# A change to a kernel

A Trainium2 kernel in Tile for eight cores. Each change is traced through the code before it is run; then its result is given, and at the end why.

## The inputs

From the reference program:

~~~python
kernel_name = 'mk_flamingo_gated_d1_seqx_r8_244991'
~~~

The reference program's inputs, by name, type and shape, before any split over the cores:

~~~text
x: bfloat16 [2, 512, 128]
ctx_768: bfloat16 [2, 154, 96]
g_xattn: bfloat16 [1]
g_ffn: bfloat16 [1]
L0_xattn_Wq: bfloat16 [128, 128]
L0_xattn_bq: bfloat16 [128]
L0_xattn_Wk: bfloat16 [96, 128]
L0_xattn_bk: bfloat16 [128]
L0_xattn_Wv: bfloat16 [96, 128]
L0_xattn_bv: bfloat16 [128]
L0_xattn_Wo: bfloat16 [128, 128]
L0_xattn_bo: bfloat16 [128]
L0_ffn_gate_w: bfloat16 [128, 8]
L0_ffn_w1: bfloat16 [8, 128, 512]
L0_ffn_b1: bfloat16 [8, 512]
L0_ffn_w2: bfloat16 [8, 512, 128]
L0_ffn_b2: bfloat16 [8, 128]
~~~

## The kernel

This version passes the check below.

~~~python
from concourse import mybir
BF = mybir.dt.bfloat16
F16 = mybir.dt.float16
F32 = mybir.dt.float32
AF = mybir.ActivationFunctionType
OP = mybir.AluOpType
AX = mybir.AxisListType
ET = mybir.EngineType
def input_shard_spec():
    return {
        "x": ("core_a", ("core_b", "hbm"), None),
        "ctx_768": ("core_a", None, None),
    }
def kernel(tc, ins, outs):
    nc = tc.nc
    out = outs[0]
    pe, dve, act, pool, sp = nc.tensor, nc.vector, nc.scalar, nc.gpsimd, nc.sync
    with tc.sbuf_pool(name="sb", bufs=1) as sb, tc.psum_pool(name="ps", bufs=1) as ps:
        def S(shape, dt, name):
            return sb.tile(shape, dt, name=name)
        def P(shape, dt, name, bank):
            return ps.tile(shape, dt, name=name, offset=bank * 2048)
        ident = S([128, 128], BF, "ident")
        onesb = S([128, 128], BF, "onesb")
        cmat = S([128, 128], BF, "cmat")
        x_s = S([128, 128], BF, "x_s")
        c_s = S([77, 192], BF, "c_s")
        wk = S([97, 128], BF, "wk")
        wv = S([97, 128], BF, "wv")
        wq = S([128, 128], BF, "wq")
        wo = S([128, 128], BF, "wo")
        bq = S([128, 128], BF, "bq")
        tie = S([128, 8], BF, "tie")
        bo = S([128, 1], BF, "bo")
        gw = S([128, 8], BF, "gw")
        g2 = S([128, 2], BF, "g2")
        w1 = S([128, 8, 512], BF, "w1")
        w2 = S([128, 8, 4, 128], BF, "w2")
        b1z = S([128, 512], BF, "b1z")
        b2z = S([128, 128], BF, "b2z")
        eps = S([128, 1], F32, "eps")
        cT = S([97, 256], BF, "cT")
        Vm = S([128, 4, 160], F16, "Vm")
        Vr = S([128, 4, 32], F16, "Vr")
        OM = S([128, 160], F16, "OM")
        OR = S([128, 32], F16, "OR")
        ohP = S([128, 4, 32], F16, "ohP")
        mask = S([128, 4], F32, "mask")
        mr = S([128, 4], F32, "mr")
        mrd = S([128, 32], F32, "mrd")
        mh = S([128, 16], F32, "mh")
        w1_d = ins["L0_ffn_w1"].rearrange("e d h -> d e h")
        w2_d = ins["L0_ffn_w2"].rearrange("e (p c) d -> p e (c d)", c=4)
        Km = [S([128, 128], F16, f"Km{j}") for j in range(4)]
        Pm = [S([128, 4, 128], BF, f"Pm{j}") for j in range(5)]
        sc = float(8 ** -0.5)
        M = S([128, 264], F16, "M")
        KR = S([128, 16, 32], F16, "KR")
        with tc.manual_schedule(engines={ET.PE, ET.Activation, ET.DVE, ET.Pool, ET.SP}):
            act.preload_act_table_set("natural_log_exp_and_others")
            dve.memset(onesb[:], 1.0)
            dve.memset(bq[:], 0.0)
            sp.dma_start(out=x_s[:], in_=ins["x"][0, :, :])
            sp.dma_start(out=wq[:], in_=ins["L0_xattn_Wq"][:, :])
            sp.dma_start(out=c_s[:], in_=ins["ctx_768"][0, :, :].rearrange("(p t) d -> p (t d)", t=2))
            sp.dma_start(out=wk[0:96, :], in_=ins["L0_xattn_Wk"][:, :])
            sp.dma_start(out=wk[96:97, :], in_=ins["L0_xattn_bk"][:].unsqueeze(0))
            sp.dma_start(out=g2[:, 0:1], in_=ins["g_xattn"][:].unsqueeze(0).to_broadcast([128, 1]))
            sp.dma_start(out=g2[:, 1:2], in_=ins["g_ffn"][:].unsqueeze(0).to_broadcast([128, 1]))
            sp.dma_start(out=wv[0:96, :], in_=ins["L0_xattn_Wv"][:, :])
            sp.dma_start(out=wo[:], in_=ins["L0_xattn_Wo"][:, :])
            pool.affine_select(ident[:], onesb[:], pattern=[[-1, 128]], compare_op=OP.is_equal, fill=0.0, base=0, channel_multiplier=1)
            pool.dma_start(out=bq[0:1, :], in_=ins["L0_xattn_bq"][:].unsqueeze(0))
            pool.dma_start(out=wv[96:97, :], in_=ins["L0_xattn_bv"][:].unsqueeze(0))
            pool.memset(b1z[:], -1e30)
            pool.dma_start(out=gw[:], in_=ins["L0_ffn_gate_w"][:, :])
            pool.dma_start(out=bo[:], in_=ins["L0_xattn_bo"][:].unsqueeze(1))
            for g in range(4):
                (sp, pool)[g % 2].dma_start(out=b1z[34 * g : 34 * g + 2, :], in_=ins["L0_ffn_b1"][2 * g : 2 * g + 2, :])
            pool.memset(OR[:], 0.0)
            for g in range(4):
                pool.memset(OR[32 * g : 32 * g + 26, 8 * g : 8 * g + 8], 1.0)
            for e in range(8):
                pool.memset(tie[:, e : e + 1], -e * 2.0**-31)
            pool.memset(b2z[:], 0.0)
            pool.dma_start(out=b2z[0:8, :], in_=ins["L0_ffn_b2"][:, :])
            pool.memset(ohP[:], 0.0)
            for i in range(2):
                e = slice(4 * i, 4 * i + 4)
                sp.dma_start(out=w1[:, e, :], in_=w1_d[:, e, :])
                sp.dma_start(out=w2[:, e, :, :].rearrange("p e c d -> p e (c d)"), in_=w2_d[:, e, :])
            dve.memset(eps[:], 1e-5)
            dve.memset(cT[:], 0.0)
            dve.memset(cT[96:97, 0:128], 1.0)
            dve.memset(cT[96:97, 128:256].rearrange("p (g k) -> p g k", g=4)[:, :, 0:26], 1.0)
            dve.memset(Vm[:], 0.0)
            dve.memset(OM[:], 0.0)
            dve.memset(OM[:].rearrange("p (j f) -> p j f", f=40)[:, :, 0:8], 1.0)
            dve.tensor_reduce(mask[:], ident[:].rearrange("p (q j d) -> p j q d", q=4, j=4), AX.XY, OP.add)
            dve.tensor_reduce(mh[:], ident[:].rearrange("p (h d) -> p h d", h=16), AX.X, OP.add)
            dve.tensor_reduce(mr[:], ident[:].rearrange("p (r k) -> p r k", r=4), AX.X, OP.add)
            dve.tensor_copy(mrd[:].rearrange("p (r d) -> p r d", r=4), mr[:].unsqueeze(2).to_broadcast([128, 4, 8]))
            act.activation(cmat[:], ident[:], AF.Copy, bias=-1.0 / 128)
            act.activation(M[:, 0:128], ident[:], AF.Copy, bias=-1.0 / 128)
            act.activation(M[:, 136:264], ident[:], AF.Copy)
            def dummy(k, t):
                for _ in range(k):
                    pe.matmul(t, lhsT=onesb[:], rhs=onesb[:])
            def dummy_cols(k, t):
                for _ in range(k):
                    for q in range(4):
                        pe.matmul(t[32 * q : 32 * q + 32, :], lhsT=onesb[:, 0:32], rhs=onesb[:], skip_group_check=True)
            p_R = P([128, 4, 128], F32, "p_R", 4)
            p_d = p_R[:, 0, :]
            dummy(16, p_d)
            p_xT = P([128, 128], BF, "p_xT", 0)
            pe.transpose(p_xT[:], x_s[:], ident[:])
            st1 = S([128, 6], F32, "st1")
            ag1 = S([128, 2], F32, "ag1")
            dve.bn_stats(st1[:], x_s[:])
            dve.bn_aggr(ag1[:], st1[:])
            xT = S([128, 128], BF, "xT")
            act.activation(xT[:], p_xT[:], AF.Copy)
            p_cs = P([128, 128], F32, "p_cs", 3)
            dummy(2, p_d)
            pe.matmul(p_cs[:], lhsT=onesb[:], rhs=wq[:])
            ln1 = S([128, 1], F32, "ln1")
            rs1 = S([128, 1], F32, "rs1")
            act.activation(ln1[:], ag1[:, 1:2], AF.Ln, bias=eps[:])
            csm = S([128, 128], F32, "csm")
            dve.tensor_tensor(csm[:], p_cs[:], ag1[:, 0:1].to_broadcast([128, 128]), OP.mult)
            act.activation(rs1[:], ln1[:], AF.Exp, scale=-0.5)
            p_XW = P([128, 128], F32, "p_XW", 2)
            dummy(1, p_d)
            pe.matmul(p_XW[:], lhsT=xT[:], rhs=wq[:])
            p_cT = P([96, 160], BF, "p_cT", 1)
            pe.transpose(p_cT[:, 0:77], c_s[:, 0:96], ident[0:77, 0:77])
            pe.transpose(p_cT[:, 80:157], c_s[:, 96:192], ident[0:77, 0:77])
            XW = S([128, 128], F16, "XW")
            dve.tensor_tensor(XW[:], p_XW[:], csm[:], OP.subtract)
            dg1 = S([128, 128], F16, "dg1")
            dve.tensor_scalar(dg1[:], ident[:], rs1[:], None, OP.mult)
            ga = S([128, 2], F32, "ga")
            gsn = S([128, 2], F32, "gsn")
            gt = S([128, 2], F32, "gt")
            ge = S([128, 2], F32, "ge")
            gd = S([128, 2], F32, "gd")
            gr = S([128, 2], F32, "gr")
            gn = S([128, 2], F32, "gn")
            cTv = p_cT[:].rearrange("p (t k) -> p t k", t=2)
            act.activation(cT[0:96, 0:128].rearrange("p (t k) -> p t k", t=2), cTv[:, :, 0:64], AF.Copy)
            act.activation(
                cT[0:96, 128:256].rearrange("p (g k) -> p g k", g=4)[:, :, 0:26].rearrange("p g (t k) -> p g t k", t=2),
                cTv[:, :, 64:77].unsqueeze(1).to_broadcast([96, 4, 2, 13]),
                AF.Copy,
            )
            p_Q = P([128, 128], F32, "p_Q", 5)
            p_K = P([128, 160], F32, "p_K", 7)
            p_V = P([128, 256], F32, "p_V", 6)
            dummy(5, p_d)
            pe.matmul(p_K[:, 0:128], lhsT=wk[:], rhs=cT[:, 0:128], skip_group_check=True)
            pe.matmul(p_K[:, 128:160], lhsT=wk[:], rhs=cT[:, 128:160], skip_group_check=True)
            pe.matmul(p_Q[:], lhsT=bq[:], rhs=onesb[:], start=True, stop=False)
            pe.matmul(p_Q[:], lhsT=XW[:], rhs=dg1[:], start=False, stop=True)
            QT = S([128, 128], F16, "QT")
            act.activation(QT[:], p_Q[:], AF.Copy)
            def keys(j):
                dve.scalar_tensor_tensor(Km[j][:], p_K[:, 0:128], 1.0, mask[:, j : j + 1].to_broadcast([128, 128]), OP.mult, OP.mult)
            keys(0)
            keys(1)
            dve.scalar_tensor_tensor(ga[:], g2[:], -1.0, g2[:], OP.mult, OP.max)
            dve.tensor_scalar(gsn[:], g2[:], 0.0, 2.0, OP.is_ge, OP.mult)
            act.activation(ge[:], ga[:], AF.Exp, scale=-2.0)
            p_S = P([128, 4, 512], F32, "p_S", 0)
            def scores(j0):
                for j in (j0, j0 + 1):
                    for q in range(4):
                        s = slice(32 * q, 32 * q + 32)
                        pe.matmul(p_S[:, q, 128 * j : 128 * j + 128], lhsT=Km[j][s, 0:128], rhs=QT[s, :])
            p_Z = P([128, 128], F32, "p_Z", 6)
            def exp(j):
                if j < 4:
                    act.activation(Pm[j][:], p_S[:, :, 128 * j : 128 * j + 128], AF.Exp, scale=sc)
                else:
                    act.activation(Pm[4][:], p_R[:], AF.Exp, scale=sc)
            def values(j):
                if j < 4:
                    kw = dict(start=j == 0, stop=j == 3, skip_group_check=True)
                    for q in range(4):
                        s = slice(32 * q, 32 * q + 32)
                        pe.matmul(p_Z[s, :], lhsT=OM[:, 32 * j : 32 * j + 32], rhs=Pm[j][:, q, :], **kw)
                    for q in range(4):
                        s = slice(32 * q, 32 * q + 32)
                        pe.matmul(p_O[s, :], lhsT=Vm[:, q, 32 * j : 32 * j + 32], rhs=Pm[j][:, q, :], **kw)
                else:
                    kw = dict(start=False, stop=False, skip_group_check=True)
                    for c in range(4):
                        s = slice(32 * c, 32 * c + 32)
                        pe.matmul(p_Z[s, :], lhsT=OR[:], rhs=Pm[4][:, c, :], **kw)
                    for c in range(4):
                        s = slice(32 * c, 32 * c + 32)
                        pe.matmul(p_O[s, :], lhsT=Vr[:, c, :], rhs=Pm[4][:, c, :], **kw)
            woT = S([128, 128], BF, "woT")
            WoM = S([128, 264], F16, "WoM")
            bog = S([128, 128], F16, "bog")
            Mlo = S([128, 8], BF, "Mlo")
            WoMlo = S([128, 8], BF, "WoMlo")
            dummy(3, p_d)
            scores(0)
            pe.matmul(p_V[:, 0:128], lhsT=cT[:, 0:128], rhs=wv[:], skip_group_check=True)
            pe.matmul(p_V[:, 128:256], lhsT=cT[:, 128:256], rhs=wv[:], skip_group_check=True)
            dummy(5, p_Q[:])
            exp(0)
            dve.scalar_tensor_tensor(
                KR[:],
                p_K[:, 128:160].unsqueeze(1).to_broadcast([128, 16, 32]),
                1.0,
                mh[:].unsqueeze(2).to_broadcast([128, 16, 32]),
                OP.mult,
                OP.mult,
            )
            keys(2)
            keys(3)
            dve.tensor_copy(
                Vm[:].rearrange("p q (j f) -> p q j f", f=40)[:, :, :, 0:8],
                p_V[:, 0:128].rearrange("p (q j d) -> p q j d", q=4, j=4),
            )
            dve.scalar_tensor_tensor(
                Vr[:],
                p_V[:, 128:256].rearrange("p (c f) -> p c f", c=4),
                1.0,
                mrd[:].unsqueeze(1).to_broadcast([128, 4, 32]),
                OP.mult,
                OP.mult,
            )
            for c in range(4):
                pe.matmul(p_R[:, c, :], lhsT=KR[:, 4 * c : 4 * c + 4, :], rhs=QT[:])
            exp(1)
            p_oT = P([128, 136], F32, "p_oT", 7)
            pe.matmul(p_oT[:, 0:128], lhsT=wo[:], rhs=ident[:], skip_group_check=True)
            pe.matmul(p_oT[:, 128:136], lhsT=cmat[:], rhs=gw[:], skip_group_check=True)
            dummy(5, p_Q[:])
            scores(2)
            p_O = P([128, 128], F32, "p_O", 5)
            values(0)
            exp(4)
            exp(2)
            dve.tensor_copy(woT[:], p_oT[:, 0:128])
            dve.tensor_scalar(M[:, 128:136], p_oT[:, 128:136], 0.5, None, OP.mult)
            dve.tensor_scalar(gd[:], ge[:], 1.0, None, OP.add)
            dve.tensor_scalar(gn[:], ge[:], -1.0, 1.0, OP.mult, OP.add)
            dve.scalar_tensor_tensor(Mlo[:], p_oT[:, 128:136], 0.5, M[:, 128:136], OP.mult, OP.subtract)
            dve.reciprocal(gr[:], gd[:])
            dve.scalar_tensor_tensor(gn[:], gsn[:], -1.0, gn[:], OP.add, OP.mult)
            dve.tensor_tensor(gt[:], gn[:], gr[:], OP.mult)
            dve.scalar_tensor_tensor(bog[:], bo[:].to_broadcast([128, 128]), 1.0, gt[:, 0:1].to_broadcast([128, 128]), OP.mult, OP.mult)
            values(1)
            values(4)
            p_wm = P([128, 264], F32, "p_wm", 7)
            pe.matmul(p_wm[:], lhsT=woT[:], rhs=M[:], start=True, stop=False, skip_group_check=True)
            pe.matmul(p_wm[:, 128:136], lhsT=woT[:], rhs=Mlo[:], start=False, stop=True, skip_group_check=True)
            dve.tensor_scalar(WoM[:], p_wm[:], gt[:, 0:1], None, OP.mult)
            dve.scalar_tensor_tensor(WoMlo[:], p_wm[:, 128:136], gt[:, 0:1], WoM[:, 128:136], OP.mult, OP.subtract)
            exp(3)
            values(2)
            dummy_cols(4, p_R[:, 0, :])
            values(3)
            p_C = P([128, 128], F32, "p_C", 7)
            p_X = P([128, 136], F32, "p_X", 4)
            kw = dict(start=False, stop=False, skip_group_check=True)
            for t, c in ((p_C, slice(0, 128)), (p_X, slice(128, 264))):
                pe.matmul(t[:], lhsT=xT[:], rhs=M[:, c], start=True, stop=False, skip_group_check=True)
                pe.matmul(t[:], lhsT=bog[:], rhs=M[:, c], **kw)
            pe.matmul(p_X[:, 0:8], lhsT=xT[:], rhs=Mlo[:], **kw)
            pe.matmul(p_X[:, 0:8], lhsT=onesb[:], rhs=tie[:], **kw)
            pe.matmul(p_X[:, 0:8], lhsT=bog[:], rhs=Mlo[:], **kw)
            p_CT = P([128, 128], F32, "p_CT", 0)
            pe.matmul(p_CT[:], lhsT=M[:, 0:128], rhs=xT[:], start=True, stop=False)
            pe.matmul(p_CT[:], lhsT=M[:, 0:128], rhs=bog[:], start=False, stop=False)
            p_h = [P([128, 4, 128], F32, f"p_h{i}", i) for i in range(1, 4)]
            p_d = p_h[2][:, 0, :]
            lnZ = S([128, 128], F32, "lnZ")
            rZ = S([128, 128], F32, "rZ")
            oT = S([128, 128], F16, "oT")
            act.activation(lnZ[:], p_Z[:], AF.Ln)
            act.activation(rZ[:], lnZ[:], AF.Exp, scale=-1.0)
            dve.tensor_tensor(oT[:], p_O[:], rZ[:], OP.mult)
            dummy(4, p_d)
            pe.matmul(p_C[:], lhsT=oT[:], rhs=WoM[:, 0:128], start=False, stop=True, skip_group_check=True)
            pe.matmul(p_X[:], lhsT=oT[:], rhs=WoM[:, 128:264], **kw)
            pe.matmul(p_X[:, 0:8], lhsT=oT[:], rhs=WoMlo[:], start=False, stop=True, skip_group_check=True)
            pe.matmul(p_CT[:], lhsT=WoM[:, 0:128], rhs=oT[:], start=False, stop=True)
            dummy(9, p_d)
            sq = S([128, 128], F32, "sq")
            ssq = S([128, 1], F32, "ssq")
            ln2 = S([128, 1], F32, "ln2")
            rs2 = S([128, 1], F32, "rs2")
            rs2h = S([128, 1], F16, "rs2h")
            dmA = [S([128, 128], BF, f"dmA{t}") for t in range(2)]
            mx = S([128, 1], F32, "mx")
            mx2 = S([128, 2], F32, "mx2")
            mA = S([128, 2], F32, "mA")
            x1T = S([128, 128], F16, "x1T")
            ohT = S([128, 128], F16, "ohT")
            xnT = [S([128, 128], F16, f"xnT{t}") for t in range(2)]
            act.activation(sq[:], p_C[:], AF.Square, accum_out=ssq[:])
            dve.tensor_reduce(mx[:], p_X[:, 0:8], AX.X, OP.max)
            dve.tensor_reduce(mx2[:], p_X[:, 0:8].rearrange("p (i t) -> p t i", t=2), AX.X, OP.max)
            dve.tensor_tensor(mA[:], mx2[:], mx[:].to_broadcast([128, 2]), OP.is_equal)
            dve.tensor_tensor(
                ohP[:, :, 0:8],
                p_X[:, 0:8].unsqueeze(1).to_broadcast([128, 4, 8]),
                mx[:].unsqueeze(2).to_broadcast([128, 4, 8]),
                OP.is_equal,
            )
            for t in range(2):
                (dve, pool)[t].tensor_tensor(dmA[t][:], ident[:], mA[:, t : t + 1].to_broadcast([128, 128]), OP.mult)
            p_oh = P([128, 128], F32, "p_oh", 6)
            pe.matmul(p_oh[:], lhsT=ohP[:].rearrange("p g e -> p (g e)"), rhs=ident[:])
            dve.tensor_copy(ohT[:], p_oh[:])
            act.activation(ln2[:], ssq[:], AF.Ln, scale=1.0 / 128, bias=eps[:])
            act.activation(x1T[:], p_CT[:], AF.Copy)
            act.activation(rs2h[:], ln2[:], AF.Exp, scale=-0.5)
            p_h.insert(0, P([128, 4, 128], F32, "p_h0", 0))
            act.preload_act_table_set("gelu_and_others")
            p_n = [P([128, 128], F32, f"p_n{t}", (5, 7)[t]) for t in range(2)]
            for t in range(2):
                pe.matmul(p_n[t][:], lhsT=rs2h[:].to_broadcast([128, 128]), rhs=dmA[t][:])
            for t in range(2):
                dve.tensor_tensor(xnT[t][:], p_n[t][:], x1T[:], OP.mult)
            b1v = b1z[:].rearrange("p (m c) -> p m c", c=4)
            for c in range(4):
                for i in range(4):
                    s = slice(32 * i, 32 * i + 8)
                    pe.matmul(p_h[i][:, c, :], lhsT=b1v[s, :, c], rhs=ohT[s, :], start=c == 0, stop=False, skip_group_check=True)
            td = S([128, 8], F32, "td")
            tr = S([128, 8], F32, "tr")
            te = S([128, 8], F32, "te")
            ts = S([128, 1], F32, "ts")
            tw = S([128, 1], F32, "tw")
            sg = S([128, 1], F32, "sg")
            gAB = S([128, 2], F32, "gAB")
            x1r = S([128, 128], F32, "x1r")
            dve.tensor_copy(x1r[:], p_X[:, 8:136])
            hx = S([128, 1], F32, "hx")
            th = S([128, 8], F32, "th")
            dve.tensor_copy(rs2[:], rs2h[:])
            dve.scalar_tensor_tensor(hx[:], mx[:], -1.0, rs2[:], OP.mult, OP.mult)
            def router():
                act.activation(th[:], p_X[:, 0:8], AF.Tanh, scale=rs2[:], bias=hx[:])
                dve.tensor_scalar(td[:], th[:], -1.0, 1.0, OP.mult, OP.add)
                dve.reciprocal(tr[:], td[:])
                dve.scalar_tensor_tensor(te[:], th[:], 1.0, tr[:], OP.add, OP.mult)
                dve.tensor_reduce(ts[:], te[:], AX.X, OP.add)
                dve.reciprocal(tw[:], ts[:])
                dve.tensor_tensor(sg[:], tw[:], gt[:, 1:2], OP.mult)
                dve.tensor_scalar(gAB[:], mA[:], sg[:], None, OP.mult)
            p_B = P([128, 128], F32, "p_B", 7)
            base = S([128, 128], F32, "base")
            h = []
            for i in range(4):
                for t in range(2):
                    w1v = w1[:, 2 * i + t, :].rearrange("p (m c) -> p m c", c=4)
                    for c in range(4):
                        pe.matmul(p_h[i][:, c, :], lhsT=w1v[:, :, c], rhs=xnT[t][:], start=False, stop=t == 1 and c == 3, skip_group_check=True)
                hi = S([128, 4, 128], BF, f"h{i}")
                act.activation(hi[:], p_h[i][:], AF.Gelu)
                h.append(hi)
                if i == 0:
                    router()
            pe.matmul(p_B[:], lhsT=ohT[:], rhs=b2z[:])
            dve.scalar_tensor_tensor(base[:], p_B[:], sg[:], x1r[:], OP.mult, OP.add)
            p_Y = [P([128, 128], F32, f"p_Y{t}", (5, 6)[t]) for t in range(2)]
            for i, t in ((0, 0), (0, 1), (1, 0), (1, 1), (2, 0), (3, 0), (2, 1), (3, 1)):
                for c in range(4):
                    pe.matmul(p_Y[t][:], lhsT=h[i][:, c, :], rhs=w2[:, 2 * i + t, c, :], start=i == 0 and c == 0, stop=i == 3 and c == 3)
            accA = S([128, 128], F32, "accA")
            acc = S([128, 128], BF, "mine")
            dve.scalar_tensor_tensor(accA[:], p_Y[0][:], gAB[:, 0:1], base[:], OP.mult, OP.add)
            dve.scalar_tensor_tensor(acc[:], p_Y[1][:], gAB[:, 1:2], accA[:], OP.mult, OP.add)
        every = S([128, 1024], BF, "every")
        with tc.collective(replica_groups=[list(range(8))], shared_outs=[every[:]], sems=1) as cc:
            (recv,) = cc.sems
            cc.remote_dma_broadcast_einops(every[:], acc[:], remote_sem=recv, repeat="R (p f) d -> S (R p) (f d)", sizes={"f": 8})
            cc.wait_inc(recv, 16, acquire=[every[:]])
        nc.sync.dma_start(out=out[:, :, :].flatten().rearrange("(p f) -> p f", p=128), in_=every[:])
~~~

## The check

Each version is built for the chip and then run in the instruction-level simulator with its race detector on. The run must end, and the outputs must be finite and agree with the reference within bounds. A version can fail by a data race, a semaphore race, a deadlock, NaN or inf, wrong values, a read of memory that it has not written, or a refusal by the build. The simulator fills memory that was never written with NaN and refuses most reads of bytes that still belong to an earlier tile. Tile gives a tile its slot at its first write; tiles of one tag take their slots in the order in which the code first writes them, while other ready work may be reordered; a deadlock over slots is found when the kernel is built.

## Change 1, to the kernel above

~~~diff
--- before.py
+++ after.py
@@ -49,6 +49,12 @@
         mr = S([128, 4], F32, "mr")
         mrd = S([128, 32], F32, "mrd")
         mh = S([128, 16], F32, "mh")
+        mhb = S([128, 32], BF, "mhb")
+        sq2 = S([128, 2, 160], BF, "sq2")
+        kc = S([128, 160], F16, "kc")
+        n2 = S([32, 2], F32, "n2")
+        bad = S([128, 1], BF, "bad")
+        fl = S([1, 1], mybir.dt.int32, "fl")
         w1_d = ins["L0_ffn_w1"].rearrange("e d h -> d e h")
         w2_d = ins["L0_ffn_w2"].rearrange("e (p c) d -> p e (c d)", c=4)
         Km = [S([128, 128], F16, f"Km{j}") for j in range(4)]
@@ -83,6 +89,9 @@
             for e in range(8):
                 pool.memset(tie[:, e : e + 1], -e * 2.0**-31)
             pool.memset(b2z[:], 0.0)
+            pool.memset(mhb[:], 0.0)
+            pool.memset(sq2[:, 1, 128:160], 0.0)
+            pool.memset(bad[:], 0.0)
             pool.dma_start(out=b2z[0:8, :], in_=ins["L0_ffn_b2"][:, :])
             pool.memset(ohP[:], 0.0)
             for i in range(2):
@@ -97,9 +106,6 @@
             dve.memset(OM[:], 0.0)
             dve.memset(OM[:].rearrange("p (j f) -> p j f", f=40)[:, :, 0:8], 1.0)
             dve.tensor_reduce(mask[:], ident[:].rearrange("p (q j d) -> p j q d", q=4, j=4), AX.XY, OP.add)
-            dve.tensor_reduce(mh[:], ident[:].rearrange("p (h d) -> p h d", h=16), AX.X, OP.add)
-            dve.tensor_reduce(mr[:], ident[:].rearrange("p (r k) -> p r k", r=4), AX.X, OP.add)
-            dve.tensor_copy(mrd[:].rearrange("p (r d) -> p r d", r=4), mr[:].unsqueeze(2).to_broadcast([128, 4, 8]))
             act.activation(cmat[:], ident[:], AF.Copy, bias=-1.0 / 128)
             act.activation(M[:, 0:128], ident[:], AF.Copy, bias=-1.0 / 128)
             act.activation(M[:, 136:264], ident[:], AF.Copy)
@@ -119,6 +125,7 @@
             ag1 = S([128, 2], F32, "ag1")
             dve.bn_stats(st1[:], x_s[:])
             dve.bn_aggr(ag1[:], st1[:])
+            dve.tensor_reduce(mh[:], ident[:].rearrange("p (h d) -> p h d", h=16), AX.X, OP.add)
             xT = S([128, 128], BF, "xT")
             act.activation(xT[:], p_xT[:], AF.Copy)
             p_cs = P([128, 128], F32, "p_cs", 3)
@@ -129,6 +136,7 @@
             act.activation(ln1[:], ag1[:, 1:2], AF.Ln, bias=eps[:])
             csm = S([128, 128], F32, "csm")
             dve.tensor_tensor(csm[:], p_cs[:], ag1[:, 0:1].to_broadcast([128, 128]), OP.mult)
+            dve.tensor_reduce(mr[:], ident[:].rearrange("p (r k) -> p r k", r=4), AX.X, OP.add)
             act.activation(rs1[:], ln1[:], AF.Exp, scale=-0.5)
             p_XW = P([128, 128], F32, "p_XW", 2)
             dummy(1, p_d)
@@ -140,6 +148,8 @@
             dve.tensor_tensor(XW[:], p_XW[:], csm[:], OP.subtract)
             dg1 = S([128, 128], F16, "dg1")
             dve.tensor_scalar(dg1[:], ident[:], rs1[:], None, OP.mult)
+            dve.tensor_copy(mrd[:].rearrange("p (r d) -> p r d", r=4), mr[:].unsqueeze(2).to_broadcast([128, 4, 8]))
+            dve.tensor_copy(mhb[:, 0:16], mh[:])
             ga = S([128, 2], F32, "ga")
             gsn = S([128, 2], F32, "gsn")
             gt = S([128, 2], F32, "gt")
@@ -211,6 +221,11 @@
             pe.matmul(p_V[:, 128:256], lhsT=cT[:, 128:256], rhs=wv[:], skip_group_check=True)
             dummy(5, p_Q[:])
             exp(0)
+            dve.tensor_copy(kc[:], p_K[:])
+            for j in (2, 3):
+                pool.tensor_tensor(Km[j][:], kc[:, 0:128], mask[:, j : j + 1].to_broadcast([128, 128]), OP.mult)
+            pool.tensor_tensor(sq2[:, 0, :], kc[:], kc[:], OP.mult)
+            pool.tensor_tensor(sq2[:, 1, 0:128], QT[:], QT[:], OP.mult)
             dve.scalar_tensor_tensor(
                 KR[:],
                 p_K[:, 128:160].unsqueeze(1).to_broadcast([128, 16, 32]),
@@ -219,8 +234,6 @@
                 OP.mult,
                 OP.mult,
             )
-            keys(2)
-            keys(3)
             dve.tensor_copy(
                 Vm[:].rearrange("p q (j f) -> p q j f", f=40)[:, :, :, 0:8],
                 p_V[:, 0:128].rearrange("p (q j d) -> p q j d", q=4, j=4),
@@ -253,9 +266,13 @@
             dve.reciprocal(gr[:], gd[:])
             dve.scalar_tensor_tensor(gn[:], gsn[:], -1.0, gn[:], OP.add, OP.mult)
             dve.tensor_tensor(gt[:], gn[:], gr[:], OP.mult)
-            dve.scalar_tensor_tensor(bog[:], bo[:].to_broadcast([128, 128]), 1.0, gt[:, 0:1].to_broadcast([128, 128]), OP.mult, OP.mult)
             values(1)
+            pool.tensor_tensor(bog[:], bo[:].to_broadcast([128, 128]), gt[:, 0:1].to_broadcast([128, 128]), OP.mult)
             values(4)
+            p_n2 = P([32, 320], F32, "p_n2", 4)
+            pe.matmul(p_n2[:], lhsT=mhb[:], rhs=sq2[:].rearrange("p t k -> p (t k)"))
+            dve.tensor_reduce(n2[:], p_n2[:].rearrange("p (t k) -> p t k", t=2), AX.X, OP.max)
+            pool.tensor_scalar(bad[0:32, :], n2[:, 0:1], n2[:, 1:2], 32768.0, OP.mult, OP.is_ge)
             p_wm = P([128, 264], F32, "p_wm", 7)
             pe.matmul(p_wm[:], lhsT=woT[:], rhs=M[:], start=True, stop=False, skip_group_check=True)
             pe.matmul(p_wm[:, 128:136], lhsT=woT[:], rhs=Mlo[:], start=False, stop=True, skip_group_check=True)
@@ -263,8 +280,10 @@
             dve.scalar_tensor_tensor(WoMlo[:], p_wm[:, 128:136], gt[:, 0:1], WoM[:, 128:136], OP.mult, OP.subtract)
             exp(3)
             values(2)
-            dummy_cols(4, p_R[:, 0, :])
             values(3)
+            p_f = P([128, 1], F32, "p_f", 1)
+            pe.matmul(p_f[:], lhsT=onesb[:], rhs=bad[:])
+            dve.tensor_copy(fl[:], p_f[0:1, :])
             p_C = P([128, 128], F32, "p_C", 7)
             p_X = P([128, 136], F32, "p_X", 4)
             kw = dict(start=False, stop=False, skip_group_check=True)
@@ -277,8 +296,7 @@
             p_CT = P([128, 128], F32, "p_CT", 0)
             pe.matmul(p_CT[:], lhsT=M[:, 0:128], rhs=xT[:], start=True, stop=False)
             pe.matmul(p_CT[:], lhsT=M[:, 0:128], rhs=bog[:], start=False, stop=False)
-            p_h = [P([128, 4, 128], F32, f"p_h{i}", i) for i in range(1, 4)]
-            p_d = p_h[2][:, 0, :]
+            p_d = P([128, 128], F32, "p_dd", 3)[:]
             lnZ = S([128, 128], F32, "lnZ")
             rZ = S([128, 128], F32, "rZ")
             oT = S([128, 128], F16, "oT")
@@ -286,6 +304,52 @@
             act.activation(rZ[:], lnZ[:], AF.Exp, scale=-1.0)
             dve.tensor_tensor(oT[:], p_O[:], rZ[:], OP.mult)
             dummy(4, p_d)
+            lim = 10000.0 / sc
+            def guarded():
+                ma = S([128, 4], F32, "ma")
+                mb = S([128, 4], F32, "mb")
+                sK = S([128, 512], F32, "sK")
+                rK = S([128, 128], F32, "rK")
+                mq = S([128, 4, 32], BF, "mq")
+                Of = S([128, 128], F32, "Of")
+                Zl = S([128, 128], F32, "Zl")
+                Zr = S([128, 128], F32, "Zr")
+                for q in range(4):
+                    s = slice(32 * q, 32 * q + 32)
+                    p_a = P([128, 512], F32, f"p_a{q}", 1)
+                    p_b = P([128, 512], F32, f"p_b{q}", 2)
+                    p_c = P([128, 384], F32, f"p_c{q}", 3)
+                    for j in range(4):
+                        c = slice(128 * j, 128 * j + 128)
+                        pe.matmul(p_a[:, c], lhsT=Km[j][s, :], rhs=QT[s, :], skip_group_check=True)
+                        pe.matmul(p_b[:, c], lhsT=QT[s, :], rhs=Km[j][s, :], skip_group_check=True)
+                    kr = KR[:, 4 * q : 4 * q + 4, :]
+                    pe.matmul(p_c[:, 0:128], lhsT=QT[:], rhs=kr, skip_group_check=True)
+                    pe.matmul(p_c[:, 128:256], lhsT=kr, rhs=QT[:], skip_group_check=True)
+                    dve.tensor_reduce(ma[:], p_b[:].rearrange("p (j k) -> p j k", j=4), AX.X, OP.max)
+                    dve.tensor_reduce(mb[:], p_c[:, 0:128].rearrange("p (j k) -> p j k", j=4)[:, :, 0:26], AX.X, OP.max)
+                    dve.tensor_scalar(sK[:], p_a[:], lim, -lim, OP.min, OP.max)
+                    dve.tensor_scalar(rK[:], p_c[:, 128:256], lim, -lim, OP.min, OP.max)
+                    dve.tensor_tensor(ma[:], ma[:], mb[:], OP.max)
+                    dve.tensor_scalar(mq[:], ma[:].unsqueeze(2).to_broadcast([128, 4, 32]), lim, -lim, OP.min, OP.max)
+                    for j in range(4):
+                        pe.matmul(p_b[:, 128 * j : 128 * j + 128], lhsT=mq[:, j, 0:1].to_broadcast([128, 128]), rhs=ident[:], skip_group_check=True)
+                    pe.matmul(p_c[:, 256:384], lhsT=mq[:].rearrange("p j k -> p (j k)"), rhs=ident[:], skip_group_check=True)
+                    for a, m in ((sK[:], p_b[:]), (rK[:], p_c[:, 256:384])):
+                        dve.tensor_tensor(a, a, m, OP.subtract)
+                        dve.tensor_scalar(a, a, 100.0, None, OP.min)
+                    for j in range(4):
+                        act.activation(Pm[j][:, q, :], sK[:, 128 * j : 128 * j + 128], AF.Exp, scale=sc)
+                    act.activation(Pm[4][:, q, :], rK[:], AF.Exp, scale=sc)
+                for j in (0, 4, 1, 2, 3):
+                    values(j)
+                act.activation(Zl[:], p_Z[:], AF.Ln)
+                act.activation(Zr[:], Zl[:], AF.Exp, scale=-1.0)
+                act.activation(Of[:], p_O[:], AF.Copy)
+                pool.tensor_tensor(oT[:], Of[:], Zr[:], OP.mult)
+            flag = nc.values_load(fl[0:1, 0:1], engines=[ET.PE, ET.Activation, ET.DVE, ET.Pool], skip_runtime_bounds_check_because="only compared with zero")
+            with tc.If(flag != 0, preferred_fallthrough_block=False):
+                guarded()
             pe.matmul(p_C[:], lhsT=oT[:], rhs=WoM[:, 0:128], start=False, stop=True, skip_group_check=True)
             pe.matmul(p_X[:], lhsT=oT[:], rhs=WoM[:, 128:264], **kw)
             pe.matmul(p_X[:, 0:8], lhsT=oT[:], rhs=WoMlo[:], start=False, stop=True, skip_group_check=True)
@@ -321,7 +385,7 @@
             act.activation(ln2[:], ssq[:], AF.Ln, scale=1.0 / 128, bias=eps[:])
             act.activation(x1T[:], p_CT[:], AF.Copy)
             act.activation(rs2h[:], ln2[:], AF.Exp, scale=-0.5)
-            p_h.insert(0, P([128, 4, 128], F32, "p_h0", 0))
+            p_h = [P([128, 4, 128], F32, f"p_h{i}", i) for i in range(4)]
             act.preload_act_table_set("gelu_and_others")
             p_n = [P([128, 128], F32, f"p_n{t}", (5, 7)[t]) for t in range(2)]
             for t in range(2):
~~~

### Trace

1. The hunks in order.
   - New SBUF tiles: mhb, sq2, kc, n2, bad, fl. Three Pool memsets on mhb, on sq2's tail and on bad.
   - The reductions of mh and mr and the copy to mrd move later on DVE; mhb[:, 0:16] is copied from mh.
   - kc is copied from p_K; Pool builds Km2, Km3 and sq2; `keys(2)`, `keys(3)` go.
   - bog moves to Pool. p_n2 is added in bank 4; n2 and bad follow.
   - `dummy_cols` goes. p_f is added in bank 1, with fl.
   - p_d becomes a new tile "p_dd" in bank 3; p_h1 to p_h3 are no longer created there.
   - `guarded()` is added under `tc.If`: p_a in bank 1, p_b in bank 2, p_c in bank 3, four tiles each.
   - All four p_h tiles are created later, in banks 0 to 3.

2. Moved statistics. mh is reduced after `bn_aggr`; its readers are `mhb[:, 0:16]` and KR, both later on DVE. mr is reduced after csm, mrd is copied after dg1, and Vr reads mrd later. mhb columns 16 to 31 come from the Pool memset, and the DVE copy to columns 0 to 15 is ordered by Tile. Every byte has a writer before its reader.

3. Is Pool given a PSUM operand? The Trainium skill's PSUM page says that GpSimd cannot touch PSUM. In the lines this change adds, Pool reads kc, mask, QT, bo, gt, n2 and fl, and in `guarded()` Of and Zr. All are SBUF; p_O goes through `act.activation(Of[:], p_O[:], AF.Copy)` first. Closed by those operands.

4. kc. `dve.tensor_copy(kc[:], p_K[:])` reads 160 columns; the two matmuls wrote 0:128 and 128:160. It stands before KR and before p_oT takes bank 7. Km2 and Km3 hold fp16 of K times 0 or 1, as `keys` gave. sq2[:, 0, :] takes all 160 columns, sq2[:, 1, 0:128] takes QT squared, and 128:160 is memset. All 320 columns are written.

5. p_n2. Bank 4 holds p_R before it. p_R's last reader is exp(4), issued earlier, and `dummy_cols(4, p_R[:, 0, :])` is deleted, so p_R has no later access. The output is [32, 320] fp32, 1280 bytes, inside one 2 KiB bank. mhb is [128, 32], so M = 32. n2 is [32, 2]. bad[0:32] is the compare result and bad[32:128] is the memset. p_X takes bank 4 after the n2 reduce. This lifetime is tidy.

6. p_f. Bank 1 belonged to p_S until exp(3), which `values(3)` needs before the p_f matmul on the same PE queue. Its shape is [128, 1]; the copy to fl converts row 0 to int32. All 128 rows of bad are written. fl precedes `values_load`, and the flag is loaded on the four engines that `guarded()` uses.

7. Operands in `guarded()`. With q = 0: p_a has 4 × 128 fp32 = 2048 bytes, p_b the same, p_c 384 × 4 = 1536 bytes. Each p_a matmul has K = 32 rows and a [128, 128] output. Each start clears the bank's bits but not its data, and no group here accumulates across columns. p_b's columns are overwritten by the mq matmuls after the ma reduce has read them. mb reads 26 of 32 columns of each block. p_c 256:384 is written before its read. For q = 3 the slices are 96:128, and KR[:, 12:16, :]. The arithmetic and shapes hold.

8. Values again. `for j in (0, 4, 1, 2, 3)` starts p_Z and p_O at j = 0 with start=True in each quadrant and stops at j = 3. Banks 6 and 5 still hold p_Z and p_O; their later owners, p_oh and p_n0, come after. Pm0 to Pm4 are rewritten for every q before `values`. Ln and Exp use the loaded table set. oT is rewritten before p_C reads it. Nothing fails here.

9. Bank 3, followed through time. `p_d = P([128, 128], F32, "p_dd", 3)[:]`. `dummy(4, p_d)` writes p_dd first, so p_dd takes bank 3's first 512 bytes here. Then `guarded()` first writes `p_c0` at offset 3 × 2048, bytes 0 to 1535 of the same bank. Then after the If, the unchanged `dummy(9, p_d)` writes p_dd again.

10. Does some line end p_dd's life before p_c0? A tile's release depends on all its accessors. p_dd's accessors are four matmuls before the If and nine after it. So p_dd's release follows the nine matmuls, which follow the If in program order on PE, while the first write of p_c0 inside the If needs the bytes p_dd holds. p_c0 waits for a release that comes after the block containing p_c0. The If is a discrete unit and cannot be interleaved with outside instructions, and the schedule is manual, so the nine dummies cannot move forward.

11. Could the fixed `offset=` excuse the overlap? In the earlier code every pair of tiles in one bank has disjoint access intervals: p_R then p_X in bank 4, p_K then p_oT then p_wm then p_C in bank 7, p_Q then p_O in bank 5. p_Z is declared before p_V is written, but first written after p_V's last listed write. No earlier interval straddles another tile. The old p_d was p_h[2] itself, which took bank 3 once and kept it. So the printed code gives no instance of a straddle being accepted. p_dd is never read, so a refusal of a stale read would not be the symptom; a slot cycle would.

12. Banks 1 and 2 for comparison. p_f's last access is the fl copy, before the If; p_S's is exp(3). p_a and p_b find free bytes, and each p_a q is last read before p_a q+1 is written. p_h1 to p_h3 first write after the If. Only bank 3 is at fault.

13. Weighing. Steps 2 to 8 close. The straddling life of p_dd is independent of input values, because the build lays out the If body whatever the flag is. The slot wait of p_c0 on p_dd should form a cycle that the build finds. The remaining doubt is whether pinned offsets are merely ordered as writes, in which case it would pass. The forecast is a deadlock over bank 3.

Verdict before the run: it deadlocks (chance of passing: 30 in 100).

### Result

The version deadlocked.

~~~text
concourse.bass_interp.DeadlockException: Deadlock detected!
Tile p_c0_441 (needed by I-430, BassTileConditionalBlock from kernel.py::351) is waiting for a slot of tag 'offset=6144 bytes=2048 bufs=1 align_bytes=32' of pool 'ps' (bufs=1); all of that tag's slots are held by p_dd_413.
If the tiles on a line above must be live at the same time, raise bufs= for their tag or give some of them another tag.
If tiles on the same bytes must be live at the same time, give one of them other bytes, for example with offset= or a larger ring window.
Core 0, ins I-615, InstMatmult from kernel.py::353 deadlocked waiting for instruction I-614, InstTensorTensor from kernel.py::349 to complete in instruction I-615
Core 0, ins I-615, InstMatmult from kernel.py::353 deadlocked waiting for instruction I-430, BassTileConditionalBlock from kernel.py::351 to start in instruction I-615
Core 0, ins I-616, InstMatmult from kernel.py::354 deadlocked waiting for instruction I-614, InstTensorTensor from kernel.py::349 to complete in instruction I-616
Core 0, ins I-616, InstMatmult from kernel.py::354 deadlocked waiting for instruction I-615, InstMatmult from kernel.py::353 to start in instruction I-616
Core 0, ins I-617, InstMatmult from kernel.py::355 deadlocked waiting for instruction I-614, InstTensorTensor from kernel.py::349 to complete in instruction I-617
Core 0, ins I-617, InstMatmult from kernel.py::355 deadlocked waiting for instruction I-616, InstMatmult from kernel.py::354 to start in instruction I-617
Core 0, ins I-618, InstMatmult from kernel.py::356 deadlocked waiting for instruction I-614, InstTensorTensor from kernel.py::349 to complete in instruction I-618
Core 0, ins I-618, InstMatmult from kernel.py::356 deadlocked waiting for instruction I-617, InstMatmult from kernel.py::355 to start in instruction I-618
Core 0, ins I-619, InstMatmult from kernel.py::114 deadlocked waiting for instruction I-618, InstMatmult from kernel.py::356 to start in instruction I-619
[cut]
~~~

## Trying a fix

Steps 9 and 10 found it: p_c0_441, needed by the conditional block I-430, waits for the slot at offset=6144, bank 3, held by p_dd_413, whose `dummy(9, p_d)` accesses follow the block. The later dummies need their own tile, first written after the If.

~~~diff
--- before.py
+++ after.py
@@ -355,4 +355,5 @@
             pe.matmul(p_X[:, 0:8], lhsT=oT[:], rhs=WoMlo[:], start=False, stop=True, skip_group_check=True)
             pe.matmul(p_CT[:], lhsT=WoM[:, 0:128], rhs=oT[:], start=False, stop=True)
+            p_d = P([128, 128], F32, "p_de", 3)[:]
             dummy(9, p_d)
             sq = S([128, 128], F32, "sq")
~~~

The last access of p_dd becomes `dummy(4, p_d)`, before the If, so p_c0 can take bank 3. p_de is first written after the block and released before p_h3. Banks 0, 4 and 7 keep open sums that the block leaves alone, while p_O and p_Z are rewritten there. The new tile adds no bytes outside bank 3. The remaining risk is a fault in the conditional body or the flag load that the deadlock hid. Chance of passing: 84 in 100.

The patched version passed the check.

The run confirms the cause of the slot cycle. It shows no second fault in the conditional body or the flag load, though it does not show that every arm ran; the patched version was not run on a chip. The patch cures the fault for the check and keeps all of the change. The dummies after the block now wait for p_c3's last use in bank 3 when the body runs. Binding p_d to a p_h3 created after the block would also do.

## Why change 1 failed

A tile's slot is released only after all its accessors, and a conditional block is scheduled as one unit. A tile first written inside the block can therefore never get its slot when a tile written earlier on the same bytes is used again after the block and that use cannot move ahead of the block, as here under the manual schedule. Before the change no block stood between the two groups of dummies, and no other tile was first written on their bytes between them.

On a chip. The build stops while the instructions are being ordered, so no program exists and nothing reaches a chip.

The trace in hindsight. The forecast was right. Steps 9 and 10 decided it. One side step slips: step 9 says p_dd takes "bank 3's first 512 bytes", but the slot that the message gives for it is 2048 bytes, the whole bank. The result settles the doubt in step 13, whether pinned offsets are "merely ordered as writes": they hold a slot with bufs=1. The patched version, which ends p_dd's accesses before the block, passed and bears this out.

To carry over. When a change puts the first write of another tile between two uses of an existing tile on overlapping bytes, check that the existing tile's last access can come before that write, since its slot is released only after all its accessors. It cannot when the write stands in a block that the access must follow, as here under the manual schedule, or when both stand in that order on one engine under a manual schedule.
